# A change to a kernel

A Trainium2 kernel in raw Bass. Each change is traced through the code before it is run; then its result is given, and at the end why.

## The inputs

From the reference program:

~~~python
kernel_name = 'mk_macaron_d1_jaxref_r8_a1b366'
_drawn_inputs = setup_inputs
def setup_inputs(seed: int=0):
    np.random.seed(seed)
    _w = jnp.asarray
    def _L0_attn_setup():
        import jax, jax.numpy as jnp
        import numpy as np
        import math
        B, L, D, H = (32, 64, 512, 32)
        HD = D // H
        key = jax.random.key(seed)
        ks = jax.random.split(key, 9)
        s = 1.0 / math.sqrt(D)
        return {'x': jax.random.normal(ks[0], (B, L, D), jnp.float32), 'Wq': jax.random.normal(ks[1], (D, D), jnp.float32) * s, 'bq': jax.random.normal(ks[2], (D,), jnp.float32) * s, 'Wk': jax.random.normal(ks[3], (D, D), jnp.float32) * s, 'bk': jax.random.normal(ks[4], (D,), jnp.float32) * s, 'Wv': jax.random.normal(ks[5], (D, D), jnp.float32) * s, 'bv': jax.random.normal(ks[6], (D,), jnp.float32) * s, 'Wo': jax.random.normal(ks[7], (D, D), jnp.float32) * s, 'bo': jax.random.normal(ks[8], (D,), jnp.float32) * s}
    _L0_attn_in = _L0_attn_setup()
    def _L0_ffn_setup():
        import jax, jax.numpy as jnp
        import numpy as np
        B, T, D_IN, D_OUT = (8, 256, 512, 512)
        N_LORAS, RANK = (16, 32)
        SCALING = 1.0
        key = jax.random.key(seed)
        ks = jax.random.split(key, 8)
        std = 1.0 / D_IN ** 0.5
        x = jax.random.normal(ks[0], (B, T, D_IN), dtype=jnp.float32)
        idx = jax.random.randint(ks[1], (B,), 0, N_LORAS)
        gate = jax.nn.one_hot(idx, N_LORAS, dtype=jnp.float32)
        kernel = jax.random.normal(ks[2], (D_IN, D_OUT), dtype=jnp.float32) * std
        bias = jnp.zeros((D_OUT,), dtype=jnp.float32)
        lora_A = jax.random.normal(ks[3], (N_LORAS, RANK, D_IN), dtype=jnp.float32) * std
        lora_B = jax.random.normal(ks[4], (N_LORAS, D_OUT, RANK), dtype=jnp.float32) * 0.01
        lora_A_shared = jax.random.normal(ks[5], (RANK, D_IN), dtype=jnp.float32) * std
        lora_B_shared = jax.random.normal(ks[6], (D_OUT, RANK), dtype=jnp.float32) * 0.01
        return {'x': x, 'gate': gate, 'kernel': kernel, 'bias': bias, 'lora_A': lora_A, 'lora_B': lora_B, 'lora_A_shared': lora_A_shared, 'lora_B_shared': lora_B_shared}
    _L0_ffn_in = _L0_ffn_setup()
    _d = {'L0_attn_x': _L0_attn_in['x'], 'L0_attn_Wq': _L0_attn_in['Wq'], 'L0_attn_bq': _L0_attn_in['bq'], 'L0_attn_Wk': _L0_attn_in['Wk'], 'L0_attn_bk': _L0_attn_in['bk'], 'L0_attn_Wv': _L0_attn_in['Wv'], 'L0_attn_bv': _L0_attn_in['bv'], 'L0_attn_Wo': _L0_attn_in['Wo'], 'L0_attn_bo': _L0_attn_in['bo'], 'L0_ffn_gate': _L0_ffn_in['gate'], 'L0_ffn_kernel': _L0_ffn_in['kernel'], 'L0_ffn_bias': _L0_ffn_in['bias'], 'L0_ffn_lora_A': _L0_ffn_in['lora_A'], 'L0_ffn_lora_B': _L0_ffn_in['lora_B'], 'L0_ffn_lora_A_shared': _L0_ffn_in['lora_A_shared'], 'L0_ffn_lora_B_shared': _L0_ffn_in['lora_B_shared']}
    _x0 = _d['L0_attn_x']
    _d['L0_attn_x'] = jax.random.normal(jax.random.fold_in(jax.random.key(seed), 1), (2, 1024, 512), dtype=_x0.dtype)
    del _x0
    return _d
def setup_inputs(seed=0):
    import zlib
    import numpy as np
    out = dict(_drawn_inputs(seed))
    spreads = {'L0_ffn_bias': (0.0, 0.1)}
    factors = {'L0_attn_bq': 8.0, 'L0_attn_bk': 8.0}
    for name, (base, spread) in spreads.items():
        noise = np.random.default_rng([zlib.crc32(name.encode()), seed]).standard_normal(out[name].shape)
        drawn = base * np.exp(spread * noise) if base else spread * noise
        out[name] = jnp.asarray(drawn.astype(out[name].dtype))
    for name, factor in factors.items():
        out[name] = (out[name] * factor).astype(out[name].dtype)
    return out
~~~

## The kernel

This version passes the check below. Parts that the changes do not touch are left out, as marked.

~~~python
from contextlib import ExitStack
import concourse.bass as bass
from concourse import mybir
F32 = mybir.dt.float32
F32R = mybir.dt.float32r
BF16 = mybir.dt.bfloat16
ALU = mybir.AluOpType
ACT = mybir.ActivationFunctionType
AX = mybir.AxisListType
P = 128
D = 512
NI = D // P
HD = 16
HEADS = D // HD
TOK = 2048
SEQ = 1024
BATCH = TOK // SEQ
CH = 512
CT = CH // P
NCH = TOK // CH
GROUPS = 8
GT = TOK // GROUPS // P
GC = GROUPS // NCH
LORAS = 16
RANK = 32
LCH = LORAS * RANK // P
EPS = 1e-5
FMIN = -3.0e38
HG = 4
NG = HEADS // HG
UNITS = BATCH * NG
VC = HD + 1
PARTS = 3
TERMS = [(0, 0), (0, 1), (0, 2), (1, 0), (1, 1), (2, 0)]
KROWS = HD * len(TERMS)
SROWS = KROWS + 2
NPACK = 3
LOADS = 3 * len(TERMS) + 1
QT = SEQ // P
STEPS = [(c, kt) for c in range(2) for kt in range(CT * (c + 1))]
NS = len(STEPS)
DIAG = [s for s, (c, kt) in enumerate(STEPS) if kt >= CT * c]
PBUF = 3
class Events:
    def __init__(self, sem, step=1, ahead=0):
        self.sem, self.step, self.ahead = sem, step, ahead
    def __getitem__(self, n):
        return self.sem, (n + (self.ahead + 1)) * self.step
def give_ahead(eng, events):
    for e in events:
        if e.ahead:
            eng.sem_inc(e.sem, e.ahead * e.step)
def project(pe, psum, left, right, done=None):
# ... lines 54 to 58 left out
    if done is not None:
        last.then_inc(done, 1)
def low_rank_down(pe, psum, a_fac, x_t, g, done):
    terms = [(0, 1), (1, 0), (0, 0)]
    for n, (a, b) in enumerate(terms):
        for ic in range(NI):
            last = pe.matmul(psum, a_fac[a][:, g, ic, :, :, :].rearrange("p n s r -> p (n s r)"), x_t[b][:, ic, g * GT * P:(g + 1) * GT * P],
                             start=(n == 0 and ic == 0), stop=(n == len(terms) - 1 and ic == NI - 1))
    last.then_inc(done, 1)
def group_a_hi(act, a_fac, a_all, g, group, done):
    src = a_all[:, :, bass.ds(group, 1), :].to_broadcast([P, NI, 2, RANK])
    act.activation(a_fac[0][:, g, :, :, 0, :], src, ACT.Copy).then_inc(done, 1)
def group_a_lo(dve, a_fac, a_all, g, group, done):
    src = a_all[:, :, bass.ds(group, 1), :].to_broadcast([P, NI, 2, RANK])
    dve.tensor_tensor(a_fac[1][:, g, :, :, 0, :], src, a_fac[0][:, g, :, :, 0, :].bitcast(F32), ALU.subtract).then_inc(done, 1)
def low_rank_up(pe, psum, h_t, b_fac, group, done):
    for h in (1, 0):
        last = pe.matmul(psum, h_t, b_fac[h][:, bass.ds(group, 1), :].rearrange("p a d -> p (a d)"),
                         start=False, stop=(h == 0))
    last.then_inc(done, 1)
def build(nc, x, wqT, wkT, wvT, woT, bq, bk, bv, bo, gate, ffn_w, ffn_b, lora_a, lora_b, lora_as, lora_bs, out):
    with ExitStack() as whole:
        def dram(name, shape, dt):
            return nc.dram_tensor(name, shape, dt, kind="Internal").ap()
        def sb(name, shape, dt=F32):
            return whole.enter_context(nc.sbuf_tensor(name, shape, dt))
        b_scr = dram("b_scr", (GROUPS * RANK, D), F32)
        x1_scr = dram("x1_scr", (TOK, D), F32)
        q_scr = dram("q_scr", (PARTS, BATCH * D, SEQ), BF16)
        k_scr = dram("k_scr", (PARTS, BATCH * D, SEQ), BF16)
        v_scr = dram("v_scr", (UNITS, SEQ, HG * VC), F32)
        o_scr = dram("o_scr", (UNITS, SEQ, HG * HD), F32)
        with ExitStack() as raw:
            w_ffn_raw = raw.enter_context(nc.sbuf_tensor("w_ffn_raw", [P, NI, D], F32))
            b_raw = raw.enter_context(nc.sbuf_tensor("b_raw", [P, GROUPS, D], F32))
        w_ffn_lo = sb("w_ffn_lo", [P, NI, D], F32R)
        b_lo = sb("b_lo", [P, GROUPS, D], F32R)
        w_ffn, b_fac = [sb("w_ffn_hi", [P, NI, D], F32R), w_ffn_lo], [sb("b_hi", [P, GROUPS, D], F32R), b_lo]
        ident = sb("ident", [P, P])
        causal = sb("causal", [P, CH])
        ps = whole.enter_context(nc.psum_tensor("ps", [P, 8, 512], F32))
        small = sb("small", [P, 8])
        neg_half, eps = small[:, 0:1], small[:, 1:2]
        half_bias = sb("half_bias", [P, D])
        a_all = sb("a_all", [P, NI, GROUPS, RANK])
        a_fac = [sb(f"a_fac{h}", [P, GC, NI, 2, 2, RANK], F32R) for h in range(2)]
        shared = (ident, causal, ps, neg_half, eps, half_bias, w_ffn, a_all, a_fac, b_fac)
        stage_a(nc, shared, w_ffn_raw, b_raw, x, wqT, wkT, wvT, bq, bk, bv, bo, gate, ffn_w, ffn_b, lora_a, lora_b, lora_as, lora_bs,
                b_scr, x1_scr, q_scr, k_scr, v_scr)
        stage_b(nc, ps, ident, causal, q_scr, k_scr, v_scr, o_scr)
        stage_c(nc, shared, woT, x1_scr, o_scr, out)
def stage_a(nc, shared, w_ffn_raw, b_raw, x, wqT, wkT, wvT, bq, bk, bv, bo, gate, ffn_w, ffn_b, lora_a, lora_b, lora_as, lora_bs,
            b_scr, x1_scr, q_scr, k_scr, v_scr):
    ident, causal, ps, neg_half, eps, half_bias, w_ffn, a_all, a_fac, b_fac = shared
    with ExitStack() as ctx:
        every = []
        QKBUF = 4
        def sb(name, shape, dt=F32):
            return ctx.enter_context(nc.sbuf_tensor("a_" + name, shape, dt))
        def events(name, step=1, ahead=0):
            every.append(Events(ctx.enter_context(nc.semaphore("a_" + name)), step, ahead))
            return every[-1]
        with ExitStack() as raw:
            w_raw = [raw.enter_context(nc.sbuf_tensor(f"a_w_{n}_raw", [P, NI, D], F32)) for n in "qkv"]
            lora_ab = [raw.enter_context(nc.sbuf_tensor(f"adapters_{n}", [P, LCH, D], F32)) for n in "ab"]
        w_lo = [sb(f"w_{n}_lo", [P, NI, D], F32R) for n in "qkv"]
        w_qkv = [[sb(f"w_{n}_hi", [P, NI, D], F32R), w_lo["qkv".index(n)]] for n in "qkv"]
        x_in = sb("x_in", [P, CT, D])
        x_n = sb("x_n", [P, CT, D])
        x_t = [sb(f"x_t{h}", [P, NI, CH], F32R) for h in range(2)]
        x1 = sb("x1", [P, CT, D])
        h_t = sb("h_t", [P, GC, GT * P], F32R)
        x1_b = sb("x1_b", [P, 2, D])
        stats, moments = sb("stats", [P, 2, CT, 6]), sb("moments", [P, 2, CT, 2])
        var_eps, rstd = sb("var_eps", [P, 2, CT]), sb("rstd", [P, 2, CT])
        qk = sb("qk", [P, QKBUF, CH])
        rest = sb("rest", [P, QKBUF, CH])
        parts = sb("parts", [P, QKBUF, PARTS, CH], BF16)
        v_tile = sb("v_tile", [P, 2, HEADS, VC])
        biases = sb("biases", [P, 2, D])
        b_qk = sb("b_qk", [P, 2, NI])
# ... lines 140 to 159 left out
        v_made, v_taken = events("v_made"), events("v_taken")
        v_out = [events(f"v_out{n}", 16, 1) for n in range(2)]
        qk_made, qk_taken = events("qk_made", ahead=1), events("qk_taken", ahead=CT)
        part1, rest_ok, part2, qk_cut = events("part1"), events("rest_ok"), events("part2"), events("qk_cut", ahead=QKBUF)
        parts_out = [events(f"parts_out{n}", 16, 1) for n in range(QKBUF)]
# ... lines 165 to 170 left out
        def _(sp):
            def load_x(tile, t):
                sp.dma_start(x_in[:, t:t + 1, :], x_view[:, bass.ds(tile, 1), :]).then_inc(x_loaded[t].sem, 16)
            def load_rows(dst, src, signal):
                sp.dma_start(dst, src.rearrange("(c p) d -> p c d", p=P)).then_inc(signal.sem, 16)
            sp.dma_start(gate_rows[:, :, :], gate.rearrange("(c p) b -> p c b", p=P)).then_inc(gate_in.sem, 16)
            load_x(0, 0)
# ... lines 178 to 183 left out
            for dst, src in ((half_bias[:, :], ffn_b), (biases[:, 0, :], bv), (biases[:, 1, :], bo),
                             (b_qk[:, 0, :], bq), (b_qk[:, 1, :], bk)):
                sp.dma_start(dst, src).then_inc(params_in.sem, 16)
            load_rows(w_raw[2][:, :, :], wvT, w_loaded[2])
            for half in range(2):
                sp.wait_ge(*up_taken[half])
                sp.dma_start(b_scr[half * P:(half + 1) * P, :], x1[:, half, :]).then_inc(up_out.sem, 16)
            sp.wait_ge(*up_out[1])
            for at in (0, 2 * RANK):
                sp.dma_start(b_raw[at:at + RANK, :, :],
                             b_scr.rearrange("(b r) d -> r b d", r=RANK)).then_inc(b_loaded.sem, 16)
                sp.dma_start(b_raw[at + RANK:at + 2 * RANK, :, :],
                             lora_bs.unsqueeze(1).to_broadcast([RANK, GROUPS, D])).then_inc(b_loaded.sem, 16)
            load_rows(w_raw[0][:, :, :], wqT, w_loaded[0])
            load_rows(w_raw[1][:, :, :], wkT, w_loaded[1])
            def chunk(i, last):
                row, half = i // 2, i % 2
                for t in range(CT):
                    if not last:
                        sp.wait_ge(*ffn_taken[i * CT + t])
                        load_x((i + 1) * CT + t, t)
                    sp.wait_ge(*x1b_made[i * CT + t])
                    sp.dma_start(x1_view[:, bass.ds(i * CT + t, 1), :],
                                 x1_b[:, t % 2:t % 2 + 1, :]).then_inc(x1_out[t % 2].sem, 16)
                for t in range(CT):
                    sp.wait_ge(*v_taken[i * CT + t])
                    dst = v_scr[bass.ds(row * NG, NG), bass.ds(half * CH + t * P, P), :].rearrange("g p v -> p g v")
                    src = v_tile[:, t % 2, :, :].rearrange("p (g h) v -> p g (h v)", g=NG)
                    sp.dma_start(dst, src).then_inc(v_out[t % 2].sem, 16)
                for j in range(2 * NI):
                    scr = (q_scr, k_scr)[j // NI]
                    sp.wait_ge(*qk_cut[i * 2 * NI + j])
                    dst = scr[:, bass.ds(row * D + (j % NI) * P, P), bass.ds(half * CH, CH)].rearrange("s p n -> p s n")
                    sp.dma_start(dst, parts[:, j % QKBUF, :, :]).then_inc(parts_out[j % QKBUF].sem, 16)
            with sp.Fori(0, NCH - 1) as i:
                chunk(i, False)
            chunk(NCH - 1, True)
            for n in range(2):
                sp.wait_ge(*x1_out[n][NCH * CT // 2 - 1])
                sp.wait_ge(*v_out[n][NCH * CT // 2 - 1])
            for out in parts_out:
                sp.wait_ge(*out[NCH * 2 * NI // QKBUF - 1])
        @block.gpsimd
        def _(pool):
            give_ahead(pool, every)
            pool.memset(delta[:, :], 0.0).then_inc(zeroed.sem, 1)
            for n in range(P // RANK):
                pool.wait_ge(*zeroed[n])
                pool.affine_select(out=delta[:, :], in_=delta[:, :], compare_op=ALU.not_equal, fill=1.0,
                                   base=-n * RANK, pattern=[[-1, RANK]], channel_multiplier=1).then_inc(zeroed.sem, 1)
            pool.memset(neg_half, -0.5).then_inc(consts.sem, 1)
            pool.memset(eps, EPS).then_inc(consts.sem, 1)
            pool.memset(ident[:, :], 0.0).then_inc(consts.sem, 1)
            pool.memset(causal[:, :], 0.0).then_inc(consts.sem, 1)
            pool.wait_ge(*consts[3])
            pool.affine_select(out=ident[:, :], in_=ident[:, :], compare_op=ALU.not_equal, fill=1.0, base=0,
                               pattern=[[-1, P]], channel_multiplier=1).then_inc(consts.sem, 1)
            pool.affine_select(out=causal[:, CH - P:CH], in_=causal[:, CH - P:CH], compare_op=ALU.is_ge,
                               fill=FMIN, base=0, pattern=[[-1, P]], channel_multiplier=1).then_inc(consts.sem, 1)
            pool.memset(v_tile[:, :, :, HD:VC], 1.0).then_inc(consts.sem, 1)
            def rstd_of(ln, i, t):
                pool.wait_ge(*mom_ok[ln][i * CT + t])
                pool.tensor_tensor(var_eps[:, ln, t:t + 1], moments[:, ln, t, 1:2], eps, ALU.add).then_inc(var_ok[ln].sem, 1)
                pool.wait_ge(*var_ok[ln][i * CT + t])
                pool.tensor_tensor(rstd[:, ln, t:t + 1], var_eps[:, ln, t:t + 1], neg_half,
                                   ALU.pow).then_inc(rstd_ok[ln].sem, 1)
            def add_bias(i, t):
                pool.wait_ge(*norm_ok[0][i * CT + t])
                pool.tensor_tensor(x_in[:, t, :], x_in[:, t, :], half_bias[:, :], ALU.add).then_inc(xb_made.sem, 1)
            def store_x1(i, t):
                pool.wait_ge(*ffn_taken[i * CT + t])
                pool.wait_ge(*x1_out[t % 2][i * (CT // 2) + t // 2 - 1])
                pool.tensor_tensor(x1_b[:, t % 2, :], x1[:, t, :], biases[:, 1, :], ALU.add).then_inc(x1b_made.sem, 1)
            def chunk(i, last):
                for t in range(CT):
                    rstd_of(1, i, t)
                    if t:
                        store_x1(i, t - 1)
                store_x1(i, CT - 1)
                if not last:
                    for t in range(CT):
                        rstd_of(0, i + 1, t)
                    for t in range(CT):
                        add_bias(i + 1, t)
            for t in range(CT):
                rstd_of(0, 0, t)
            pool.wait_ge(*params_in[0])
            pool.tensor_scalar(half_bias[:, :], half_bias[:, :], 0.5, None, ALU.mult).then_inc(scaled.sem, 1)
            pool.tensor_scalar(b_qk[:, 0, :], b_qk[:, 0, :], float(HD) ** -0.5, None, ALU.mult).then_inc(scaled.sem, 1)
            pool.wait_ge(*scaled[0])
            for t in range(CT):
                add_bias(0, t)
            with pool.Fori(0, NCH - 1) as i:
                chunk(i, False)
            chunk(NCH - 1, True)
        @block.scalar
        def _(act):
            def turn_hi(i, n):
                act.wait_ge(*turned[i * 2 * CT + n])
                if n >= CT:
                    act.wait_ge(*ffn_made[i * CT + n - CT])
                at = n % CT * P
                act.activation(x_t[0][:, :, at:at + P], ps[:, 2 + n % 2, :].rearrange("p (c n) -> p c n", c=NI),
                               ACT.Copy).then_inc(t_hi.sem, 1)
            def second_part(i, j):
                act.wait_ge(*rest_ok[i * 2 * NI + j])
                act.activation(parts[:, j % QKBUF, 1, :], rest[:, j % QKBUF, :], ACT.Copy).then_inc(part2.sem, 1)
            def weights(n):
                act.wait_ge(*w_loaded[n][0])
                if n < 2:
                    for half in range(2):
                        act.wait_ge(*up_made[half])
                act.activation(w_qkv[n][0][:, :, :], w_raw[n][:, :, :], ACT.Copy).then_inc(w_hi[n].sem, 1)
            def chunk(i, first):
                act.wait_ge(*qk_made[i * 2 * NI - 1])
                for n in range(CT):
                    turn_hi(i, n)
                for g in range(GC):
                    group_a_hi(act, a_fac, a_all, g, i * GC + g, a_hi.sem)
                for g in range(GC):
                    act.wait_ge(*h_made[i * GC + g])
                    act.wait_ge(*ffn_made[i * CT - 1])
                    act.activation(h_t[:, g, :], ps[:, g, 0:GT * P], ACT.Copy).then_inc(h_hi.sem, 1)
                if first:
                    act.wait_ge(*b_loaded[0])
                for g in range(GC):
                    group = bass.ds(i * GC + g, 1)
                    act.activation(b_fac[0][:, group, :], b_raw[:, group, :], ACT.Copy).then_inc(b_hi.sem, 1)
                if first:
                    weights(2)
                turn_hi(i, CT)
                turn_hi(i, CT + 1)
                if first:
                    weights(0)
                turn_hi(i, CT + 2)
                turn_hi(i, CT + 3)
                if first:
                    weights(1)
                    act.wait_ge(*scaled[1])
                for j in range(2 * NI):
                    kq, n = j // NI, i * 2 * NI + j
                    act.wait_ge(*qk_made[n])
                    act.wait_ge(*qk_cut[n - QKBUF])
                    act.activation(qk[:, j % QKBUF, :], ps[:, 4 + j % 4, :], ACT.Identity,
                                   bias=b_qk[:, kq, j % NI:j % NI + 1],
                                   scale=(float(HD) ** -0.5, 1.0)[kq]).then_inc(qk_taken.sem, 1)
                    if j:
                        second_part(i, j - 1)
                    act.wait_ge(*qk_taken[n])
                    act.wait_ge(*parts_out[j % QKBUF][i * (2 * NI // QKBUF) + j // QKBUF - 1])
                    act.activation(parts[:, j % QKBUF, 0, :], qk[:, j % QKBUF, :], ACT.Copy).then_inc(part1.sem, 1)
                second_part(i, 2 * NI - 1)
            act.wait_ge(*as_loaded[0])
# ... lines 337 to 351 left out
        def _(dve):
            def norm(ln, i, t, rows):
                dve.bn_stats(stats[:, ln, t, :], rows).then_inc(st_ok[ln].sem, 1)
                dve.wait_ge(*st_ok[ln][i * CT + t])
                dve.sem_inc(waited.sem, 1)
                dve.bn_aggr(moments[:, ln, t, :], stats[:, ln, t, :]).then_inc(mom_ok[ln].sem, 1)
            def norm_out(ln, i, t, rows):
                dve.wait_ge(*rstd_ok[ln][i * CT + t])
                dve.tensor_scalar(x_n[:, t, :], rows, moments[:, ln, t, 0:1], rstd[:, ln, t:t + 1],
                                  ALU.subtract, ALU.mult).then_inc(norm_ok[ln].sem, 1)
            def turn_lo(i, n):
                dve.wait_ge(*t_hi[i * 2 * CT + n])
                at = n % CT * P
                dve.tensor_tensor(x_t[1][:, :, at:at + P], ps[:, 2 + n % 2, :].rearrange("p (c n) -> p c n", c=NI),
                                  x_t[0][:, :, at:at + P].bitcast(F32), ALU.subtract).then_inc(t_cut.sem, 1)
            def lo_part(pair, raw, *at):
                return dve.tensor_tensor(pair[1][at], raw[at], pair[0][at].bitcast(F32), ALU.subtract)
            def weights(n):
                dve.wait_ge(*w_hi[n][0])
                lo_part(w_qkv[n], w_raw[n], slice(None), slice(None), slice(None)).then_inc(w_cut[n].sem, 1)
            def third_part(i, j):
                dve.wait_ge(*part2[i * 2 * NI + j])
# ... lines 374 to 383 left out
            def v_sum(i, t):
                dve.wait_ge(*v_made[i * CT + t])
                dve.wait_ge(*v_out[t % 2][i * (CT // 2) + t // 2 - 1])
                dve.tensor_tensor(v_tile[:, t % 2, :, 0:HD], ps[:, 4 + t, :].rearrange("p (h d) -> p h d", h=HEADS),
                                  biases[:, 0, :].rearrange("p (h d) -> p h d", h=HEADS), ALU.add).then_inc(v_taken.sem, 1)
            def chunk(i, first, last):
                for t in range(CT):
                    turn_lo(i, t)
# ... lines 392 to 398 left out
                for g in range(GC):
                    dve.wait_ge(*b_hi[i * GC + g])
                    lo_part(b_fac, b_raw, slice(None), bass.ds(i * GC + g, 1), slice(None)).then_inc(b_cut.sem, 1)
                if first:
                    weights(2)
# ... lines 404 to 451 left out
            for ic in range(NI):
                dve.wait_ge(*wf_hi[ic])
                lo_part(w_ffn, w_ffn_raw, slice(None), ic, slice(None)).then_inc(wf_cut.sem, 1)
            for half in range(2):
                dve.wait_ge(*up_made[half])
# ... lines 457 to 465 left out
        def _(pe):
            def turn(i, n):
# ... lines 468 to 472 left out
                mm.then_inc(turned.sem, 1)
            def rows(t):
                return lambda h, ic: x_t[h][:, ic, t * P:(t + 1) * P]
            def ffn_base(i, t):
# ... lines 477 to 512 left out
            def chunk(i):
                turn(i, 0)
                turn(i, 1)
                ffn_base(i, 0)
                turn(i, 2)
                turn(i, 3)
                ffn_base(i, 1)
                down(i, 0)
                down(i, 1)
                ffn_base(i, 2)
                up(i, 0)
                up(i, 1)
                ffn_base(i, 3)
                up(i, 2)
                up(i, 3)
                turn(i, CT)
                turn(i, CT + 1)
                v_rows(i, 0)
                turn(i, CT + 2)
                v_rows(i, 1)
                turn(i, CT + 3)
                v_rows(i, 2)
                v_rows(i, 3)
                for j in range(2 * NI):
                    at = j % NI * P
                    if j < CT:
                        pe.wait_ge(*v_taken[i * CT + j])
                    else:
                        pe.wait_ge(*qk_taken[i * 2 * NI + j - CT])
                    pe.wait_ge(*w_cut[j // NI][0])
                    project(pe, ps[:, 4 + j % 4, :], lambda h, ic: w_qkv[j // NI][h][:, ic, at:at + P],
                            lambda h, ic: x_t[h][:, ic, :], qk_made.sem)
            with pe.Fori(0, NCH) as i:
                chunk(i)
def score_jobs():
    first = [("max", 0, h, q, 0, (q + 1) * P) for q in range(CT) for h in range(HG)]
    second = []
    for q in range(CT):
        for h in range(HG):
            second += [("max", 1, h, q, 0, CH), ("max", 1, h, q, CH, (q + 1) * P)]
    return first, second
def stage_b(nc, ps, ident, causal, q_scr, k_scr, v_scr, o_scr):
    with ExitStack() as ctx:
        every = []
        def sb(name, shape, dt=F32):
            return ctx.enter_context(nc.sbuf_tensor("b_" + name, shape, dt))
        def events(name, step=1, ahead=0):
            every.append(Events(ctx.enter_context(nc.semaphore("b_" + name)), step, ahead))
            return every[-1]
        S_BANK, O_BANK, RING, NRING = 0, 4, 5, 3
        AHEAD = 2
        q_pack = [sb(f"q_pack{n}", [SROWS, 2, HG, CH], BF16) for n in range(NPACK)]
        k_pack = [sb(f"k_pack{n}", [SROWS, HG, SEQ], BF16) for n in range(NPACK)]
        v_pack = [sb(f"v_pack{n}", [P, QT, HG * VC]) for n in range(NPACK)]
        probs = sb("probs", [P, PBUF, HG, CH])
        top = sb("top", [P, 4, HG * CT])
        neg_top = sb("neg_top", [HG * CT, 2, 2, P], BF16)
        o_t = sb("o_t", [P, 2, CH])
        inv = sb("inv", [P, 2, HG * CT])
        o_rows = sb("o_rows", [P, 2, HG * CT, HD])
        def width(s):
            c, kt = STEPS[s]
            return CH - max(0, kt - CT * c) * P
        first, second = score_jobs()
        ring_start = first + [("turn", 0)] + second
        J0 = len(ring_start)
# ... lines 579 to 593 left out
        OUT_LAG = 0
        by_step = jobs_by_step()
        ring = sum(by_step, [])
        J = len(ring)
        tail = [[("turn", 1)] if s == 0 else [("out", 0)] if s == CT + OUT_LAG else [("out", 1)] if s == NS - 1 else []
                for s in range(NS)]
        EMPTY = (20, 36)
        slot = [n + sum(n >= e for e in EMPTY) for n in range(J)]
        SLOTS = J + len(EMPTY)
        SHIFT = -J0 % NRING
        assert SLOTS % NRING == 0
        def bank(n):
            return RING + slot[n] % NRING
        def earlier(n):
            s = slot[n]
            while True:
                s -= NRING
                if s < 0:
                    return slot.index(s + SLOTS) - J
                if s in slot:
                    return slot.index(s)
        def ring_of(more):
            return ring if more else sum(tail, [])
        loaded = [events(f"loaded{n}", 16 * LOADS) for n in range(NPACK)]
        ones_ok = events("ones_ok", NPACK * 2 + 1)
        ring_made, ring_taken = events("ring_made"), events("ring_taken", ahead=NRING)
        top_ok, neg_hi = events("top_ok"), events("neg_hi")
        neg_in = [events(f"neg_in{c}", 32, 1) for c in range(2)]
        s_made, s_taken = events("s_made"), events("s_taken", ahead=2)
        masked = events("masked")
        pv_made = events("pv_made", ahead=PBUF)
        o_taken = events("o_taken", ahead=1)
        inv_ok = events("inv_ok")
        o_out = [events(f"o_out{c}", 16, 1) for c in range(2)]
        waited = events("waited")
        block = ctx.enter_context(nc.Block())
        TRIPLES = (UNITS - 2) // NPACK
        def over_units(eng, unit):
            with eng.Fori(0, TRIPLES) as i:
                for r in range(NPACK):
                    unit(i * NPACK + r, r, i, True, True)
            for u in range(TRIPLES * NPACK, UNITS):
                unit(u, u % NPACK, u // NPACK, u + 1 < UNITS, u + 2 < UNITS)
        @block.sync
        def _(sp):
            def load(u, r):
                rows = HG * HD
                for n, (q_part, k_part) in enumerate(TERMS):
                    at = slice(n * HD, (n + 1) * HD)
                    for c in range(2):
                        src = q_scr[q_part, bass.ds(u * rows, rows), c * CH:(c + 1) * CH].rearrange("(h d) n -> d h n", h=HG)
                        sp.dma_start(q_pack[r][at, c, :, :], src).then_inc(loaded[r].sem, 16)
                    src = k_scr[k_part, bass.ds(u * rows, rows), :].rearrange("(h d) n -> d h n", h=HG)
                    sp.dma_start(k_pack[r][at, :, :], src).then_inc(loaded[r].sem, 16)
                src = v_scr[bass.ds(u, 1), :, :].rearrange("a (t p) v -> p (a t) v", p=P)
                sp.dma_start(v_pack[r][:, :, :], src).then_inc(loaded[r].sem, 16)
            def neg_rows(u, r, c, taken):
                sp.wait_ge(*taken)
                for part in range(2):
                    sp.dma_start(q_pack[r][KROWS + part:KROWS + part + 1, c, :, :].rearrange("a h n -> a (h n)"),
                                 neg_top[:, c, part, :]).then_inc(neg_in[c].sem, 16)
            def store(u, c, taken):
                sp.wait_ge(*taken)
                dst = o_scr[bass.ds(u, 1), c * CH:(c + 1) * CH, :].rearrange("a (t p) v -> p (a t) v", p=P)
                sp.dma_start(dst, o_rows[:, c, :, :].rearrange("p (t h) d -> p t (h d)", t=CT)).then_inc(o_out[c].sem, 16)
            def unit(u, r, i, more, more2):
                neg_rows(u, r, 1, ring_taken[u * J + (J0 + ring.index(("turn", 1)))])
                if more2:
                    sp.wait_ge(*pv_made[u * NS - 1])
                    load(u + 2, (r + 2) % NPACK)
                outs = [n for n, job in enumerate(ring_of(more)) if job[0] == "out"]
                store(u, 0, ring_taken[u * J + (J0 + outs[0])])
                if more:
                    neg_rows(u + 1, (r + 1) % NPACK, 0, ring_taken[u * J + (J0 + ring.index(("turn", 0)))])
                store(u, 1, ring_taken[u * J + (J0 + outs[1])])
            load(0, 0)
            load(1, 1)
            neg_rows(0, 0, 0, ring_taken[len(first)])
            over_units(sp, unit)
            for c in range(2):
                sp.wait_ge(*o_out[c][UNITS - 1])
        @block.gpsimd
        def _(pool):
            give_ahead(pool, every)
            for n in range(NPACK):
                pool.memset(k_pack[n][KROWS:SROWS, :, :], 1.0).then_inc(ones_ok.sem, 1)
            def unit(u, r, i, more, more2):
                for s in DIAG:
                    pool.wait_ge(*s_taken[u * 2 * NS + 2 * s + 1])
                    pool.sem_inc(waited.sem, 1)
                    block_ = probs[:, s % PBUF, :, 0:P]
                    pool.affine_select(out=block_, in_=block_, compare_op=ALU.is_ge, fill=0.0, base=0,
                                       pattern=[[0, HG], [1, P]], channel_multiplier=-1).then_inc(masked.sem, 1)
            with pool.Fori(0, UNITS) as u:
                unit(u, None, None, None, None)
        @block.scalar
        def _(act):
            def exps(u, s):
                c, kt = STEPS[s]
                width = CH - max(0, kt - CT * c) * P
                act.wait_ge(*pv_made[u * NS + s - PBUF])
                for half in range(2):
                    act.wait_ge(*s_made[u * 2 * NS + 2 * s + half])
                    act.activation(probs[:, s % PBUF, 2 * half:2 * half + 2, 0:width],
                                   ps[:, S_BANK + 2 * half:S_BANK + 2 * half + 2, 0:width], ACT.Exp).then_inc(s_taken.sem, 1)
            def take_out(u, c):
                last = [n for n, (cc, _) in enumerate(STEPS) if cc == c][-1]
                act.wait_ge(*pv_made[u * NS + last])
                act.activation(o_t[:, c, :], ps[:, O_BANK, :], ACT.Copy).then_inc(o_taken.sem, 1)
            def unit(u, more):
                for s in range(1, NS):
                    exps(u, s)
                    if s == CT:
                        take_out(u, 0)
                if more:
                    exps(u + 1, 0)
                take_out(u, 1)
            act.wait_ge(*ones_ok[0])
            exps(0, 0)
            with act.Fori(0, UNITS - 1) as u:
                unit(u, True)
            unit(UNITS - 1, False)
        @block.vector
        def _(dve):
            dve.memset(ps[:, O_BANK, :], 0.0).then_inc(ones_ok.sem, 1)
            for n in range(NPACK):
                dve.memset(q_pack[n][KROWS:SROWS, :, :, :], 0.0).then_inc(ones_ok.sem, 1)
            def job(what, n, n_bank, u):
                dve.wait_ge(*ring_made[n])
                if what[0] == "max":
                    _, c, h, q, a, w = what
                    at = h * CT + q
                    if a == 0 and w == CH and c == 1:
                        dve.tensor_reduce(top[:, 1, at:at + 1], ps[:, n_bank, :], AX.X, ALU.max).then_inc(ring_taken.sem, 1)
                    else:
                        dve.sem_inc(waited.sem, 1)
                        dve.tensor_tensor_reduce(ps[:, n_bank, 0:w], ps[:, n_bank, 0:w], causal[:, CH - w:CH], 1.0, FMIN,
                                                 ALU.add, ALU.max, top[:, 2 * c, at:at + 1]).then_inc(ring_taken.sem, 1)
                elif what[0] == "turn":
                    c = what[1]
                    dve.wait_ge(*neg_in[c][(u + (1 - c)) - 1])
                    dve.tensor_scalar(neg_top[:, c, 0, :], ps[0:HG * CT, n_bank, 0:P], -1.0, None,
                                      ALU.mult).then_inc(neg_hi.sem, 1)
                    dve.wait_ge(*neg_hi[u * 2 + (2 - c)])
                    dve.scalar_tensor_tensor(out=neg_top[:, c, 1, :], in0=ps[0:HG * CT, n_bank, 0:P], scalar=-1.0,
                                             in1=neg_top[:, c, 0, :], op0=ALU.mult,
                                             op1=ALU.subtract).then_inc(ring_taken.sem, 1)
                else:
                    c = what[1]
                    banks = ps[:, n_bank, :].rearrange("p (n v) -> p n v", v=32)
                    dve.reciprocal(inv[:, c, :].unsqueeze(2), banks[:, :, HD:VC]).then_inc(inv_ok.sem, 1)
                    dve.wait_ge(*inv_ok[u * 2 + c])
                    dve.wait_ge(*o_out[c][u - 1])
                    dve.tensor_tensor(o_rows[:, c, :, :], banks[:, :, 0:HD],
                                      inv[:, c, :].unsqueeze(2).to_broadcast([P, HG * CT, HD]),
                                      ALU.mult).then_inc(ring_taken.sem, 1)
            def join_top(u, n):
                dve.wait_ge(*ring_taken[n])
                dve.tensor_tensor(top[:, 3, :], top[:, 1, :], top[:, 2, :], ALU.max).then_inc(top_ok.sem, 1)
            for n, what in enumerate(ring_start):
                job(what, n, RING + (n + SHIFT) % NRING, -1)
            join_top(0, J0 - 1)
            def unit(u, r, i, more, more2):
                for n, what in enumerate(ring_of(more)):
                    job(what, u * J + (J0 + n), bank(n), u)
                    if what == second[-1]:
                        join_top(u + 1, u * J + (J0 + n))
            with dve.Fori(0, UNITS - 1) as u:
                unit(u, None, None, True, True)
            unit(UNITS - 1, None, None, False, False)
        @block.tensor
        def _(pe):
            def job(what, n, n_bank, free, r, u, half0):
                pe.wait_ge(*ring_taken[free])
                if what[0] == "max":
                    _, c, h, q, a, w = what
                    mm = pe.matmul(ps[:, n_bank, 0:w], q_pack[r][0:KROWS, c, h, q * P:(q + 1) * P], k_pack[r][0:KROWS, h, a:a + w],
                                   start=True, stop=True)
                elif what[0] == "turn":
                    c = what[1]
                    if c == 0:
                        pe.wait_ge(*ring_taken[half0])
                    else:
                        pe.wait_ge(*top_ok[u])
                    mm = pe.transpose(ps[0:HG * CT, n_bank, 0:P], top[:, 3 * c, :], ident[:, :])
                else:
                    c = what[1]
                    pe.wait_ge(*o_taken[u * 2 + c])
                    for q in range(CT):
                        mm = pe.transpose(ps[:, n_bank, q * P:(q + 1) * P], o_t[:, c, q * P:(q + 1) * P], ident[:, :])
                mm.then_inc(ring_made.sem, 1)
            def scores(u, r, s, half):
                c, kt = STEPS[s]
                skip = max(0, kt - CT * c) * P
                if half == 0 and (s == 0 or STEPS[s - 1][0] != c):
                    pe.wait_ge(*neg_in[c][u])
                pe.wait_ge(*s_taken[u * 2 * NS + 2 * s + half - 2])
                for h in range(2 * half, 2 * half + 2):
                    mm = pe.matmul(ps[:, S_BANK + h, 0:CH - skip], k_pack[r][:, h, kt * P:(kt + 1) * P],
                                   q_pack[r][:, c, h, skip:CH], start=True, stop=True)
                mm.then_inc(s_made.sem, 1)
            def values(u, r, s):
                c, kt = STEPS[s]
                skip = max(0, kt - CT * c) * P
                if s in DIAG:
                    pe.wait_ge(*masked[u * len(DIAG) + DIAG.index(s)])
                else:
                    pe.wait_ge(*s_taken[u * 2 * NS + 2 * s + 1])
                if kt == 0:
                    pe.wait_ge(*o_taken[u * 2 + c - 1])
                for h in range(HG):
                    mm = pe.matmul(ps[32 * h:32 * h + VC, O_BANK, skip:CH], v_pack[r][:, kt, h * VC:(h + 1) * VC],
                                   probs[:, s % PBUF, h, 0:CH - skip], start=(kt == 0),
                                   stop=(kt == CT * (c + 1) - 1))
                mm.then_inc(pv_made.sem, 1)
            pe.wait_ge(*ones_ok[0])
            pe.wait_ge(*loaded[0][0])
            for n, what in enumerate(ring_start):
                job(what, n, RING + (n + SHIFT) % NRING, n - NRING, 0, -1, len(first) - 1)
            for s in range(AHEAD):
                scores(0, 0, s, 0)
                scores(0, 0, s, 1)
            def unit(u, r, i, more, more2):
                if more:
                    nr, ni = (r + 1) % NPACK, i + (r + 1) // NPACK
                    pe.wait_ge(*loaded[nr][ni])
                n = 0
                for s in range(NS):
                    jobs = (by_step if more else tail)[s]
                    for place in range(3):
                        if place != 1 and s + AHEAD < NS:
                            scores(u, r, s + AHEAD, place // 2)
                        elif place != 1 and more:
                            scores(u + 1, (r + 1) % NPACK, s + AHEAD - NS, place // 2)
                        elif place == 1:
                            values(u, r, s)
# ... lines 830 to 834 left out
def stage_c(nc, shared, woT, x1_scr, o_scr, out):
    ident, causal, ps, neg_half, eps, half_bias, w_ffn, a_all, a_fac, b_fac = shared
    with ExitStack() as ctx:
        every = []
        def sb(name, shape, dt=F32):
            return ctx.enter_context(nc.sbuf_tensor("c_" + name, shape, dt))
        def events(name, step=1, ahead=0):
            every.append(Events(ctx.enter_context(nc.semaphore("c_" + name)), step, ahead))
            return every[-1]
# ... lines 844 to 870 left out
        def _(sp):
            def load(i, row, half):
                for t in range(CT):
                    src = o_scr[bass.ds(row * NG, NG), bass.ds(half * CH + t * P, P), :].rearrange("g p v -> p g v")
                    sp.dma_start(o_in[:, t, :].rearrange("p (g v) -> p g v", g=NG), src).then_inc(o_loaded.sem, 16)
            load(0, 0, 0)
            sp.dma_start(w_in[:, :, :], woT.rearrange("(c p) d -> p c d", p=P)).then_inc(w_loaded.sem, 16)
            sp.dma_start(x1_in[:, :, :], x1_view[:, 0:CT, :]).then_inc(x1_loaded.sem, 16)
            def chunk(i, last):
                if not last:
                    sp.wait_ge(*turned[i * 2 * CT + CT - 1])
                    load(i + 1, (i + 1) // 2, (i + 1) % 2)
                    sp.wait_ge(*proj_taken[i * CT + CT - 1])
                    sp.dma_start(x1_in[:, :, :], x1_view[:, bass.ds((i + 1) * CT, CT), :]).then_inc(x1_loaded.sem, 16)
                for t in range(CT):
                    sp.wait_ge(*ffn_taken[i * CT + t])
                    sp.dma_start(out_view[:, bass.ds(i * CT + t, 1), :], y[:, t % 2:t % 2 + 1, :]).then_inc(y_out[t % 2].sem, 16)
            with sp.Fori(0, NCH - 1) as i:
                chunk(i, False)
            chunk(NCH - 1, True)
            for n in range(2):
                sp.wait_ge(*y_out[n][NCH * CT // 2 - 1])
        @block.gpsimd
        def _(pool):
            give_ahead(pool, every)
            with pool.Fori(0, NCH) as i:
                for t in range(CT):
                    pool.wait_ge(*mom_ok[i * CT + t])
                    pool.tensor_tensor(var_eps[:, t:t + 1], moments[:, t, 1:2], eps, ALU.add).then_inc(var_ok.sem, 1)
                    pool.wait_ge(*var_ok[i * CT + t])
                    pool.tensor_tensor(rstd[:, t:t + 1], var_eps[:, t:t + 1], neg_half, ALU.pow).then_inc(rstd_ok.sem, 1)
                    pool.wait_ge(*ffn_taken[i * CT + t - CT])
                    pool.tensor_tensor(x2_b[:, t, :], x2[:, t, :], half_bias[:, :], ALU.add).then_inc(x2b_made.sem, 1)
        @block.scalar
        def _(act):
            act.wait_ge(*w_loaded[0])
            act.activation(w_out[0][:, :, :], w_in[:, :, :], ACT.Copy).then_inc(w_hi.sem, 1)
            def turn_hi(i, n):
                act.wait_ge(*turned[i * 2 * CT + n])
                at = n % CT * P
                act.activation(x_t[n // CT][0][:, :, at:at + P], ps[:, 2 + n % 2, :].rearrange("p (c n) -> p c n", c=NI),
                               ACT.Copy).then_inc(t_hi.sem, 1)
            with act.Fori(0, NCH) as i:
                act.wait_ge(*proj_made[i * CT - 1])
                act.wait_ge(*ffn_made[i * CT - 1])
                for n in range(CT):
                    turn_hi(i, n)
                for g in range(GC):
                    group_a_hi(act, a_fac, a_all, g, i * GC + g, a_hi.sem)
                for n in range(CT, 2 * CT):
                    turn_hi(i, n)
                for g in range(GC):
                    act.wait_ge(*h_made[i * GC + g])
                    act.activation(h_t[:, g, :], ps[:, g, 0:GT * P], ACT.Copy).then_inc(h_hi.sem, 1)
        @block.vector
        def _(dve):
            def turn_lo(i, n):
                dve.wait_ge(*t_hi[i * 2 * CT + n])
                at = n % CT * P
                dve.tensor_tensor(x_t[n // CT][1][:, :, at:at + P], ps[:, 2 + n % 2, :].rearrange("p (c n) -> p c n", c=NI),
                                  x_t[n // CT][0][:, :, at:at + P].bitcast(F32), ALU.subtract).then_inc(t_cut.sem, 1)
            def take_ffn(i, t):
                dve.wait_ge(*ffn_made[i * CT + t])
# ... lines 934 to 1017 left out
def kernel(L0_attn_x, L0_attn_Wq, L0_attn_bq, L0_attn_Wk, L0_attn_bk, L0_attn_Wv, L0_attn_bv, L0_attn_Wo,
# ... lines 1019 to 1022 left out
    from concourse.bass_utils import run_bass_kernel_spmd
    def rows(v):
        return np.broadcast_to(np.asarray(v)[None, :], (P, D))
    shape = np.asarray(L0_attn_x).shape
# ... lines 1027 to 1046 left out
    args = [nc.dram_tensor(n, a.shape, mybir.dt.from_np(a.dtype), kind="ExternalInput").ap()
            for n, a in arrays.items()]
    out = nc.dram_tensor("out", (TOK, D), F32, kind="ExternalOutput").ap()
# ... lines 1050 to 1053 left out
~~~

## The check

Each version is built for the chip and then run in the instruction-level simulator with its race detector on. The run must end, and the outputs must be finite and agree with the reference within bounds. A version can fail by a data race, a semaphore race, a deadlock, NaN or inf, wrong values, a read of memory that it has not written, or a refusal by the build. The simulator fills memory that was never written with NaN and refuses most reads of bytes that still belong to an earlier tile. The race detector takes semaphore waits and drains, with what follows from them, as order. Queue order serves between TensorE's matmuls and transposes, except in the row-tile case below; on another engine it does not order a compute instruction's write after an earlier compute instruction's read, whatever the distance. It also counts as data races, when nothing orders them, two engines on one PSUM bank and 32-partition quadrant, reads included; two matmuls from different row tiles of one tiling mode into one bank and quadrant; and two Pool instructions in which different Q7 cores both read or both write the same 16 partitions, the cores being counted from each operand's start partition. A wait on an engine's compute instruction covers its earlier compute instructions. Most reads of SBUF or PSUM bytes last written under another tensor's name are refused, padding included.

## Change 1, to the kernel above

~~~diff
--- before.py
+++ after.py
@@ -76,6 +76,22 @@
         last = pe.matmul(psum, h_t, b_fac[h][:, bass.ds(group, 1), :].rearrange("p a d -> p (a d)"),
                          start=False, stop=(h == 0))
     last.then_inc(done, 1)
+def unit_pack(nc, ctx, name, n):
+    def sb(what, shape, dt):
+        return ctx.enter_context(nc.sbuf_tensor(f"{name}_{what}_pack{n}", shape, dt))
+    return (sb("q", [SROWS, 2, HG, CH], BF16), sb("k", [SROWS, HG, SEQ], BF16), sb("v", [P, QT, HG * VC], F32))
+def load_unit(eng, u, pack, q_scr, k_scr, v_scr, loaded):
+    q_pack, k_pack, v_pack = pack
+    rows = HG * HD
+    for n, (q_part, k_part) in enumerate(TERMS):
+        at = slice(n * HD, (n + 1) * HD)
+        for c in range(2):
+            src = q_scr[q_part, bass.ds(u * rows, rows), c * CH:(c + 1) * CH].rearrange("(h d) n -> d h n", h=HG)
+            eng.dma_start(q_pack[at, c, :, :], src).then_inc(loaded, 16)
+        src = k_scr[k_part, bass.ds(u * rows, rows), :].rearrange("(h d) n -> d h n", h=HG)
+        eng.dma_start(k_pack[at, :, :], src).then_inc(loaded, 16)
+    src = v_scr[bass.ds(u, 1), :, :].rearrange("a (t p) v -> p (a t) v", p=P)
+    eng.dma_start(v_pack[:, :, :], src).then_inc(loaded, 16)
 def build(nc, x, wqT, wkT, wvT, woT, bq, bk, bv, bo, gate, ffn_w, ffn_b, lora_a, lora_b, lora_as, lora_bs, out):
     with ExitStack() as whole:
         def dram(name, shape, dt):
@@ -102,13 +118,16 @@
         half_bias = sb("half_bias", [P, D])
         a_all = sb("a_all", [P, NI, GROUPS, RANK])
         a_fac = [sb(f"a_fac{h}", [P, GC, NI, 2, 2, RANK], F32R) for h in range(2)]
+        with ExitStack() as early:
+            pack0 = unit_pack(nc, early, "early", 0)
+        loaded0 = Events(whole.enter_context(nc.semaphore("loaded0")), 16 * LOADS)
         shared = (ident, causal, ps, neg_half, eps, half_bias, w_ffn, a_all, a_fac, b_fac)
         stage_a(nc, shared, w_ffn_raw, b_raw, x, wqT, wkT, wvT, bq, bk, bv, bo, gate, ffn_w, ffn_b, lora_a, lora_b, lora_as, lora_bs,
-                b_scr, x1_scr, q_scr, k_scr, v_scr)
-        stage_b(nc, ps, ident, causal, q_scr, k_scr, v_scr, o_scr)
+                b_scr, x1_scr, q_scr, k_scr, v_scr, pack0, loaded0)
+        stage_b(nc, ps, ident, causal, q_scr, k_scr, v_scr, o_scr, loaded0)
         stage_c(nc, shared, woT, x1_scr, o_scr, out)
 def stage_a(nc, shared, w_ffn_raw, b_raw, x, wqT, wkT, wvT, bq, bk, bv, bo, gate, ffn_w, ffn_b, lora_a, lora_b, lora_as, lora_bs,
-            b_scr, x1_scr, q_scr, k_scr, v_scr):
+            b_scr, x1_scr, q_scr, k_scr, v_scr, pack0, loaded0):
     ident, causal, ps, neg_half, eps, half_bias, w_ffn, a_all, a_fac, b_fac = shared
     with ExitStack() as ctx:
         every = []
@@ -119,10 +138,13 @@
             every.append(Events(ctx.enter_context(nc.semaphore("a_" + name)), step, ahead))
             return every[-1]
         with ExitStack() as raw:
-            w_raw = [raw.enter_context(nc.sbuf_tensor(f"a_w_{n}_raw", [P, NI, D], F32)) for n in "qkv"]
+            w_v_raw = raw.enter_context(nc.sbuf_tensor("a_w_v_raw", [P, NI, D], F32))
+        w_v = [sb(f"w_v_{s}", [P, NI, D], F32R) for s in ("lo", "hi")][::-1]
+        with ExitStack() as raw:
+            w_raw = [raw.enter_context(nc.sbuf_tensor(f"a_w_{n}_raw", [P, NI, D], F32)) for n in "qk"] + [w_v_raw]
             lora_ab = [raw.enter_context(nc.sbuf_tensor(f"adapters_{n}", [P, LCH, D], F32)) for n in "ab"]
-        w_lo = [sb(f"w_{n}_lo", [P, NI, D], F32R) for n in "qkv"]
-        w_qkv = [[sb(f"w_{n}_hi", [P, NI, D], F32R), w_lo["qkv".index(n)]] for n in "qkv"]
+        w_lo = [sb(f"w_{n}_lo", [P, NI, D], F32R) for n in "qk"]
+        w_qkv = [[sb(f"w_{n}_hi", [P, NI, D], F32R), w_lo["qk".index(n)]] for n in "qk"] + [w_v]
         x_in = sb("x_in", [P, CT, D])
         x_n = sb("x_n", [P, CT, D])
         x_t = [sb(f"x_t{h}", [P, NI, CH], F32R) for h in range(2)]
@@ -276,6 +298,13 @@
             with pool.Fori(0, NCH - 1) as i:
                 chunk(i, False)
             chunk(NCH - 1, True)
+            pool.wait_ge(*v_taken[NCH * CT - 1])
+            pool.wait_ge(*qk_made[(NCH - 1) * 2 * NI + NI - 1])
+            for n in range(2):
+                pool.wait_ge(*v_out[n][NCH // BATCH * CT // 2 - 1])
+            for stored in parts_out:
+                pool.wait_ge(*stored[NCH // BATCH * 2 * NI // QKBUF - 1])
+            load_unit(pool, 0, pack0, q_scr, k_scr, v_scr, loaded0.sem)
         @block.scalar
         def _(act):
             def turn_hi(i, n):
@@ -551,7 +580,7 @@
         for h in range(HG):
             second += [("max", 1, h, q, 0, CH), ("max", 1, h, q, CH, (q + 1) * P)]
     return first, second
-def stage_b(nc, ps, ident, causal, q_scr, k_scr, v_scr, o_scr):
+def stage_b(nc, ps, ident, causal, q_scr, k_scr, v_scr, o_scr, loaded0):
     with ExitStack() as ctx:
         every = []
         def sb(name, shape, dt=F32):
@@ -561,9 +590,8 @@
             return every[-1]
         S_BANK, O_BANK, RING, NRING = 0, 4, 5, 3
         AHEAD = 2
-        q_pack = [sb(f"q_pack{n}", [SROWS, 2, HG, CH], BF16) for n in range(NPACK)]
-        k_pack = [sb(f"k_pack{n}", [SROWS, HG, SEQ], BF16) for n in range(NPACK)]
-        v_pack = [sb(f"v_pack{n}", [P, QT, HG * VC]) for n in range(NPACK)]
+        packs = [unit_pack(nc, ctx, "b", n) for n in range(NPACK)]
+        q_pack, k_pack, v_pack = zip(*packs)
         probs = sb("probs", [P, PBUF, HG, CH])
         top = sb("top", [P, 4, HG * CT])
         neg_top = sb("neg_top", [HG * CT, 2, 2, P], BF16)
@@ -614,8 +642,8 @@
                     return slot.index(s)
         def ring_of(more):
             return ring if more else sum(tail, [])
-        loaded = [events(f"loaded{n}", 16 * LOADS) for n in range(NPACK)]
-        ones_ok = events("ones_ok", NPACK * 2 + 1)
+        loaded = [loaded0] + [events(f"loaded{n}", 16 * LOADS) for n in range(1, NPACK)]
+        ones_ok = events("ones_ok", NPACK + 1)
         ring_made, ring_taken = events("ring_made"), events("ring_taken", ahead=NRING)
         top_ok, neg_hi = events("top_ok"), events("neg_hi")
         neg_in = [events(f"neg_in{c}", 32, 1) for c in range(2)]
@@ -637,16 +665,7 @@
         @block.sync
         def _(sp):
             def load(u, r):
-                rows = HG * HD
-                for n, (q_part, k_part) in enumerate(TERMS):
-                    at = slice(n * HD, (n + 1) * HD)
-                    for c in range(2):
-                        src = q_scr[q_part, bass.ds(u * rows, rows), c * CH:(c + 1) * CH].rearrange("(h d) n -> d h n", h=HG)
-                        sp.dma_start(q_pack[r][at, c, :, :], src).then_inc(loaded[r].sem, 16)
-                    src = k_scr[k_part, bass.ds(u * rows, rows), :].rearrange("(h d) n -> d h n", h=HG)
-                    sp.dma_start(k_pack[r][at, :, :], src).then_inc(loaded[r].sem, 16)
-                src = v_scr[bass.ds(u, 1), :, :].rearrange("a (t p) v -> p (a t) v", p=P)
-                sp.dma_start(v_pack[r][:, :, :], src).then_inc(loaded[r].sem, 16)
+                load_unit(sp, u, packs[r], q_scr, k_scr, v_scr, loaded[r].sem)
             def neg_rows(u, r, c, taken):
                 sp.wait_ge(*taken)
                 for part in range(2):
@@ -666,7 +685,6 @@
                 if more:
                     neg_rows(u + 1, (r + 1) % NPACK, 0, ring_taken[u * J + (J0 + ring.index(("turn", 0)))])
                 store(u, 1, ring_taken[u * J + (J0 + outs[1])])
-            load(0, 0)
             load(1, 1)
             neg_rows(0, 0, 0, ring_taken[len(first)])
             over_units(sp, unit)
@@ -708,7 +726,6 @@
                 if more:
                     exps(u + 1, 0)
                 take_out(u, 1)
-            act.wait_ge(*ones_ok[0])
             exps(0, 0)
             with act.Fori(0, UNITS - 1) as u:
                 unit(u, True)
@@ -716,8 +733,6 @@
         @block.vector
         def _(dve):
             dve.memset(ps[:, O_BANK, :], 0.0).then_inc(ones_ok.sem, 1)
-            for n in range(NPACK):
-                dve.memset(q_pack[n][KROWS:SROWS, :, :, :], 0.0).then_inc(ones_ok.sem, 1)
             def job(what, n, n_bank, u):
                 dve.wait_ge(*ring_made[n])
                 if what[0] == "max":
@@ -806,10 +821,10 @@
                                    probs[:, s % PBUF, h, 0:CH - skip], start=(kt == 0),
                                    stop=(kt == CT * (c + 1) - 1))
                 mm.then_inc(pv_made.sem, 1)
-            pe.wait_ge(*ones_ok[0])
             pe.wait_ge(*loaded[0][0])
             for n, what in enumerate(ring_start):
                 job(what, n, RING + (n + SHIFT) % NRING, n - NRING, 0, -1, len(first) - 1)
+            pe.wait_ge(*ones_ok[0])
             for s in range(AHEAD):
                 scores(0, 0, s, 0)
                 scores(0, 0, s, 1)
~~~

### Trace

1. The hunks in order.
- New helpers `unit_pack` (SBUF tensors named `{name}_{what}_pack{n}`) and `load_unit` (19 DMAs into one pack).
- `build`: `pack0` is allocated in a closed stack `early`. Semaphore `loaded0` is made in `whole`. Both go to stage A, and `loaded0` also goes to stage B.
- Stage A allocation: `w_v_raw` comes first, then `w_v` lo and hi, then raw q, k and the adapters, overlaid by lo q, k and hi q, k.
- Stage A Pool tail: waits on `v_taken`, `qk_made`, `v_out`, `parts_out`, then `load_unit` into `pack0`.
- Stage B allocation: `packs` come from `unit_pack(nc, ctx, "b", n)`. `loaded[0]` becomes `loaded0`, and `ones_ok` has step 4.
- Stage B sync: `load` calls the helper, and `load(0, 0)` is gone.
- Stage B scalar and vector: the ACT `ones_ok` wait and three `q_pack` memsets are gone. On PE the `ones_ok` wait moves below the ring start.

2. Does the new stage A layout still respect its overlays? Let X be the first byte after `a_fac`. Each weight tensor takes 4*512*4 = 8192 bytes. `w_v_raw` and `w_v_lo` are both X..X+8192, and `w_v_hi` is X+8192..X+16384. Raw q is at +16384, raw k at +24576, adapters at +32768 and +40960. Lo q and lo k lie on their raws, while hi q and hi k lie on the adapters, ending at +49152. The old layout also ended at +49152. The ACT copy for n < 2 still waits for `up_made`, which protects the adapters. `w_v_hi` overlays no adapter, so its missing `up_made` wait does not matter.

3. Is the hi/lo order of v kept? The list is built as lo, hi and reversed by `[::-1]`, giving `[hi, lo]`. `weights(2)` writes `w_qkv[2][0]`, which is hi, and `lo_part` writes `pair[1]`, which is lo. `w_raw` is q, k, v by index. The order is right.

4. What does `pack0` cover? q takes 2*4*512*2 = 8192 bytes, k takes 4*1024*2 = 8192, and v takes 8*68*4 = 2176. So q lies on `w_v_lo`, k on `w_v_hi`, and v on the first 2176 bytes of `w_q_lo`. Can the early DMAs overwrite a weight still in use? `v_taken[15]` follows `v_made` of the last v tile, hence every PE read of `w_v`. `qk_made[3*8+3]` is index 27, a wait for 29 with `ahead=1`, so it covers q projection j=3 of the last chunk, the last reader of `w_q_lo`. The k projections j=4..7 read bytes above +24576. No overwrite race is found here.

5. Are the scratch bytes stored before Pool reads them? Unit 0 needs batch row 0, chunks 0 and 1. Each `v_out[n]` gets 2 stores a chunk, 4 in all: index 2*4//2-1 = 3, a wait for (3+2)*16 = 80, which is 16 given ahead plus 4*16. Each `parts_out` buffer gets 8/4 = 2 stores a chunk: index 2*8//4-1 = 3, also 80. Could a fifth store's partial increments fill the count? The ACT write of `parts[:, j % QKBUF, 0, :]` waits for the previous store of that buffer, and `v_sum` waits for `v_out` likewise. The fifth store is therefore issued only after the fourth has landed, and 80 means what it should.

6. Does the completion count match? `load_unit` makes 6*(2+1)+1 = 19 DMAs and `LOADS` is 3*6+1 = 19. `loaded[0][0]` waits for 304 on PE. Unit 3 reloads pack 0 from SP during unit 1 after `pv_made[u * NS - 1]`, which follows PE's first wait, so the two loads never mix. Source and destination dtypes agree (BF16 to BF16, F32 to F32), and a plain DMA is legal from the Pool queue.

7. Were the removed memsets needed? The max jobs read `q_pack[r][0:KROWS, ...]`, rows 0..95. Rows 96 and 97 are read only by `scores`, which waits for `neg_in[c][u]`. `neg_rows` writes both rows for that c, 4*512 = 2048 elements, equal to 16*128 from `neg_top`. They are fully written first.

8. What of `ones_ok`? Increments are three from Pool and one from DVE, total 4, equal to `NPACK + 1`. PE waits before the first `scores`, which reads `k_pack` rows 96 and 97. ACT's `exps(0, 0)` waits for `s_made`, and `take_out` waits for `pv_made`. Both are behind PE's wait, so the O_BANK memset is ordered too. The Pool memset touches rows 96..97 of k pack 0, while the early DMA writes rows 0..95, so they share no byte.

9. Does stage B find pack 0 at the bytes the early DMAs wrote? `early` opens at X and closes. Stage B's context starts allocating at X with `unit_pack(nc, ctx, "b", 0)`, with the same q, k, v order and shapes. The addresses agree.

10. Under which name were those bytes written? `pack0 = unit_pack(nc, early, "early", 0)` yields `early_q_pack0`, `early_k_pack0` and `early_v_pack0`. The Pool tail writes `pack0`. Stage B reads `b_q_pack0`, `b_k_pack0` and `b_v_pack0`, since its packs use name `"b"`. They are distinct tensors sharing an address.

11. Does anything write the `b_` names before the first read? `load(0, 0)` was removed. `load(1, 1)` writes pack 1, and `load(2, 2)` pack 2. The Pool memset writes only rows 96 and 97 of `b_k_pack0`. `neg_rows(0, 0, 0, ...)` writes only rows 96 and 97 of q, after ring jobs. Nothing writes rows 0..95 under the `b_` names before unit 3's load. The first reader is PE after `pe.wait_ge(*loaded[0][0])`: job `("max", 0, 0, 0, 0, 128)` reads `q_pack[0][0:96, 0, 0, 0:128]` and `k_pack[0][0:96, 0, 0:128]`. Their last writes bear the `early_` names, and the check refuses exactly such a read.

12. Do the kernel's existing overlays need the same cross-name read? `lo_part` reads `raw[at]` under the raw name it was loaded with and writes the lo tensor. Later reads use the lo name. Those overlays hand over bytes by a fresh write, whereas pack 0 is handed over with no write. Partly omitted bodies such as `unit` do not precede this first ring read in stage B.

13. Weighing: the weight reuse, scratch ordering, counts and memset removal all close. The remaining fault is certain on every schedule: stage B's first score matmul reads pack 0 under `b_` names though its bytes were last written under `early_` names. The values would be the intended ones, but the forecast is a refused read at the start of stage B.

Verdict before the run: it reads memory that it has not written, or goes out of bounds (chance of passing: 6 in 100).

### Result

The version read memory that it had not written, or went out of bounds.

~~~text
RuntimeError: Attempt to read data for sbuf tensor b_q_pack0 (id: 54) accessed memory that's potentially conflicting with
  - early_q_pack0 (line 81, 
~~~

## Trying a fix

Steps 9 to 11 found this fault: `b_q_pack0` (id 54) is the name stage B reads, and `early_q_pack0` the name the Pool tail wrote; the message is cut after "line 81". The repair must supply stage B with `pack0` itself, for q, k and v alike, while its bytes stay reserved.

~~~diff
--- before.py
+++ after.py
@@ -125,5 +125,5 @@
         stage_a(nc, shared, w_ffn_raw, b_raw, x, wqT, wkT, wvT, bq, bk, bv, bo, gate, ffn_w, ffn_b, lora_a, lora_b, lora_as, lora_bs,
                 b_scr, x1_scr, q_scr, k_scr, v_scr, pack0, loaded0)
-        stage_b(nc, ps, ident, causal, q_scr, k_scr, v_scr, o_scr, loaded0)
+        stage_b(nc, ps, ident, causal, q_scr, k_scr, v_scr, o_scr, pack0, loaded0)
         stage_c(nc, shared, woT, x1_scr, o_scr, out)
 def stage_a(nc, shared, w_ffn_raw, b_raw, x, wqT, wkT, wvT, bq, bk, bv, bo, gate, ffn_w, ffn_b, lora_a, lora_b, lora_as, lora_bs,
@@ -581,5 +581,5 @@
             second += [("max", 1, h, q, 0, CH), ("max", 1, h, q, CH, (q + 1) * P)]
     return first, second
-def stage_b(nc, ps, ident, causal, q_scr, k_scr, v_scr, o_scr, loaded0):
+def stage_b(nc, ps, ident, causal, q_scr, k_scr, v_scr, o_scr, pack0, loaded0):
     with ExitStack() as ctx:
         every = []
@@ -591,5 +591,5 @@
         S_BANK, O_BANK, RING, NRING = 0, 4, 5, 3
         AHEAD = 2
-        packs = [unit_pack(nc, ctx, "b", n) for n in range(NPACK)]
+        packs = [pack0] + [unit_pack(nc, ctx, "b", n) for n in range(NPACK)][1:]
         q_pack, k_pack, v_pack = zip(*packs)
         probs = sb("probs", [P, PBUF, HG, CH])
~~~

The early DMAs, the `k_pack` memset, `neg_rows`, the reload for unit 3 and every PE read now use the `early_` tensors. The slice drops the handles of `b` pack 0 after their allocation, so 18560 bytes from X stay reserved and pack 1 starts beyond them; the space total is unchanged. The remaining risk is a race or stale semaphore across the stage boundary that the refused read hid. The traced waits make that unlikely. Chance of passing: 88 in 100.

The patched version stopped with an error in the simulator.

~~~text
RuntimeError: Attempt to update semaphore #100 loaded0 but it's being used by a software dma
~~~

### A second try, on top of the first

The refused read is gone: unit 0 read `pack0` under its own name, and a second fault that it hid now shows. Semaphore #100, `loaded0`, was updated while in use by a software DMA. The Pool tail raises it through 19 GpSimd DMAs. The line `loaded = [loaded0] + [...]` makes it `loaded[0]` too, so SP's load of unit 3 raises it from a hardware queue. Step 6 checked only its count. A repair has to separate the two kinds of DMA: `loaded0` for the Pool load, a stage B semaphore for SP's pack 0 loads. SP's loads of pack 0 are units 3, 6, 9, 12 and 15, indices 0 to 4. PE asks for them at r=2 with `ni = i + 1`, one too many now. For r=0 and r=1, `ni` equals `i`, so `loaded[nr][i]` is right everywhere.

~~~diff
--- before.py
+++ after.py
@@ -643,5 +643,5 @@
         def ring_of(more):
             return ring if more else sum(tail, [])
-        loaded = [loaded0] + [events(f"loaded{n}", 16 * LOADS) for n in range(1, NPACK)]
+        loaded = [events(f"loaded{n}", 16 * LOADS) for n in range(NPACK)]
         ones_ok = events("ones_ok", NPACK + 1)
         ring_made, ring_taken = events("ring_made"), events("ring_taken", ahead=NRING)
@@ -822,5 +822,5 @@
                                    stop=(kt == CT * (c + 1) - 1))
                 mm.then_inc(pv_made.sem, 1)
-            pe.wait_ge(*loaded[0][0])
+            pe.wait_ge(*loaded0[0])
             for n, what in enumerate(ring_start):
                 job(what, n, RING + (n + SHIFT) % NRING, n - NRING, 0, -1, len(first) - 1)
@@ -832,5 +832,5 @@
                 if more:
                     nr, ni = (r + 1) % NPACK, i + (r + 1) // NPACK
-                    pe.wait_ge(*loaded[nr][ni])
+                    pe.wait_ge(*loaded[nr][i])
                 n = 0
                 for s in range(NS):
~~~

Pool DMAs alone now raise `loaded0`, to 304, and PE waits for that once. SP alone raises `loaded[0]`; its last wait, index 4 at u=14, asks for 5*304 = 1520, which the five loads supply. SP reloads pack 0 only behind `pv_made`, hence behind PE's wait on `loaded0`. One more semaphore is taken. The risks are a left-out line that relies on the old count and a race late in the run. Chance of passing: 87 in 100.

The patched version passed the check.

The passing run confirms one shared tensor for pack 0 and separate semaphores for Pool's and SP's loads; it was not run on a chip. For the name, the patch quiets the check over the same bytes; for the semaphore it is a cure. The early load stays, at one semaphore more. "Step 6 checked only its count" is false: it also checked reload order, dtypes and queue. The value `ni` may now be unused, which the left-out lines would have to show; `nr`, computed on the same line, is still read.

## Why change 1 failed

The deciding rule is the stated check: most reads of SBUF or PSUM bytes last written under another tensor's name are refused. By the code only the checker objects to the names: both allocations have the same base, order and shapes, and a DMA or matmul works on addresses. In the original kernel `load(0, 0)` wrote pack 0 under the name that its readers used.

The second rule comes from the second run: the simulator refuses a hardware DMA's update of a semaphore that is in use by a software DMA. The Trainium skill's page "DMA: Bandwidth & Descriptors" makes a DMA issued from GpSimd a software one and a DMA issued from SP a hardware one, and advises dedicating one semaphore to DMA. The change put both kinds on `loaded0`. The message does not name the updating instruction; that it is SP's load of unit 3 follows from the printed lines. Before the change SP issued all loads of pack 0, so `loaded[0]` had one kind of DMA. What a chip would do with the shared semaphore was not tried.

The trace in hindsight. The forecast was right for the first run. Steps 10 and 11 decided it, and they hold. The first message confirms the overlap that step 9 derived from allocation order, and the name pair of step 10. It does not name the reading instruction, so step 11's first PE job stays likely.

Missed was the second fault. Step 6 put the early load and unit 3's load on one semaphore, with the count and the order right, but did not ask whether a Pool DMA and an SP DMA may share it. Step 13's "The remaining fault" therefore counted one too few.

Step 4 rests on the left-out body of `v_rows` for the reads of `w_v`; the weights of the q and k projections stand in the printed call of `project`. The patched version keeps the weight layout, the Pool tail's waits and the dropped memsets, and its pass agrees with the trace's closings on them in the simulator, though no run tested any of these alone.

To carry over. When a prefetch into a later stage's buffer is moved ahead of that stage's allocation, check that the readers use the same tensor object as the writer; an equal address and a right count do not satisfy this checker. When the prefetch also moves to GpSimd while the buffer's later loads stay on a hardware queue, give it its own semaphore, and recount the waits on the old one.
